# A change to a kernel

A Trainium2 kernel in raw Bass. Each change is traced through the code before it is run; then its result is given, and at the end why.

## The inputs

From the reference program:

~~~python
kernel_name = 'mk_metaformer_d1_conv_nhwc256_r4_3808c6'
~~~

The reference program's inputs, by name, type and shape:

~~~text
x: float32 [4, 32, 32, 64]
L0_conv_ln_g: float32 [64]
L0_conv_ln_b: float32 [64]
L0_conv_in_proj_w: float32 [256, 64]
L0_conv_conv_w: float32 [128, 4]
L0_conv_conv_b: float32 [128]
L0_conv_x_proj_w: float32 [36, 128]
L0_conv_dt_proj_w: float32 [128, 4]
L0_conv_dt_proj_b: float32 [128]
L0_conv_A_log: float32 [128, 16]
L0_conv_D: float32 [128]
L0_conv_out_proj_w: float32 [64, 128]
L0_conv_proj_w: float32 [64, 64]
L0_conv_proj_b: float32 [64]
L0_conv_skip_scale: float32 [1]
L0_ffn_gate_w: float32 [64, 8]
L0_ffn_gate_b: float32 [8]
L0_ffn_w1: float32 [8, 64, 256]
L0_ffn_b1: float32 [8, 256]
L0_ffn_w2: float32 [8, 256, 64]
L0_ffn_b2: float32 [8, 64]
~~~

## The kernel

This version passes the check below. Parts that the changes do not touch are left out, as marked.

~~~python
from contextlib import ExitStack
import concourse.bass as bass
from concourse import mybir
ALU = mybir.AluOpType
ACT = mybir.ActivationFunctionType
AX = mybir.AxisListType.X
F32 = mybir.dt.float32
BF16 = mybir.dt.bfloat16
I32 = mybir.dt.int32
P = 128
B, H, W, C = 4, 32, 32, 64
L = H * W
T = L // P
# ... lines 14 to 17 left out
HALF = 512
E, F = 8, 256
CAP = (B * L * 5 // 4 + E - 1) // E
ET = CAP // P
LN_C_EPS, LN_EPS = 1e-6, 1e-5
R_RES, R_PRB, R_ID, ROW = C, 2 * C, 2 * C + 1, 2 * C + 2
UNITS = [(b, 0, T) for b in range(B - 1)] + [(B - 1, 0, T // 2), (B - 1, T // 2, T // 2)]
# ... lines 25 to 31 stand in the diff
    def __init__(self, eng, sem, turn, steps):
        self.eng, self.sem, self.base, self.steps, self.n = eng, sem, turn * steps, steps, 0
    def __call__(self, ins):
        self.n += 1
        assert self.n <= self.steps
        ins.then_inc(self.sem, 1)
        self.eng.wait_ge(self.sem, self.base + self.n)
    def end(self):
        assert self.n == self.steps, (self.n, self.steps)
def metaformer_layer(nc, x, ln_g, ln_b, in_proj_w, conv_w, conv_b, x_proj_w, dt_proj_w, dt_proj_b, A_log,
                     D, out_proj_w, proj_w, proj_b, skip_scale, gate_w, gate_b, w1, b1, w2, b2, out):
    x_dram = x.rearrange("b h w c -> (b h w) c").rearrange("(b t p) c -> b p t c", b=B, p=P)
    out_rows = out.rearrange("b h w c -> (b h w) c")
    out_dram = out_rows.rearrange("(b t p) c -> b p t c", b=B, p=P)
    slots_dram = nc.dram_tensor("slots", (E * CAP, ROW), F32, kind="Internal").ap()
    bc_rows = nc.dram_tensor("bc_rows", (B, 2 * N, L), F32, kind="Internal").ap()
    with ExitStack() as ctx:
        def sb(name, shape, dt=F32):
            return ctx.enter_context(nc.sbuf_tensor(name, shape, dt))
        def sem(name):
            return ctx.enter_context(nc.semaphore(name))
        Bp = ctx.enter_context(nc.psum_tensor("Bp", [P, L], F32))
        Cp = ctx.enter_context(nc.psum_tensor("Cp", [P, L], F32))
        Yp = ctx.enter_context(nc.psum_tensor("Yp", [P, L], F32))
        M0 = ctx.enter_context(nc.psum_tensor("M0", [P, HALF], F32))
        M1 = ctx.enter_context(nc.psum_tensor("M1", [P, HALF], F32))
        ident = sb("ident", [P, P])
        tri = sb("tri", [P, P], BF16)
        ones = sb("ones", [P, P], BF16)
# ... lines 61 to 73 stand in the diff
        cb = sb("cb", [P, 1])
        xbc = sb("xbc", [2 * N, P])
        xdt = sb("xdt", [R, P])
        dtw = sb("dtw", [P, R])
# ... lines 78 to 85 left out
        gfold = sb("gfold", [C, C + 1])
        skcol = sb("skcol", [P, 1])
        cen = sb("cen", [C, C])
        sk = sb("sk", [C, C])
# ... lines 90 to 96 stand in the diff
        b1c = sb("b1c", [P, 2 * E])
        b2s = sb("b2s", [P, E, C])
        tapA = sb("tapA", [P, P])
        tapB = sb("tapB", [P, P])
# ... lines 101 to 106 left out
        PW = sb("PW", [C + 1, C])
        xs_in = sb("xs_in", [P, B, T, C])
# ... lines 109 to 111 left out
        du = sb("du", [P, 2, L])
        bcs = sb("bcs", [P, 2, L])
        fs = sb("fs", [P, 6, B * T])
        fz = sb("fz", [P, B, T, C])
        xnT = sb("xnT", [P, 3, L + 3])
        small = sb("small", [P, L], mybir.dt.uint8)
        tabs = sb("tabs", [P, L])
        trel = sb("trel", [P, L])
        te = sb("te", [P, L])
        dA = sb("dA", [P, 3, L])
        h = sb("h", [P, 3, L])
        prod = sb("prod", [P, 4, L])
        csb = sb("csb", [P, CSLOTS, L])
# ... lines 125 to 148 stand in the diff
            for d in dims:
                size *= d
            flat = buf[:, :, :].rearrange("p a l -> p (a l)")[:, start:start + size]
            names = "abcd"[:len(dims)]
# ... lines 153 to 158 left out
        squares = within(prod, 0, B * T, C)
        rows4 = within(h, 0, 4, ET, ROW)
        rows3 = within(csb, 0, 3, ET, ROW)
# ... lines 162 to 168 left out
        fin = within(dA, 2 * L, ET, C).bitcast(I32)
        x_first, x_rest = sem("x_first"), sem("x_rest")
        w_first, w_in, late_in = sem("w_first"), sem("w_in"), sem("late_in")
        pool_const, pool_init = sem("pool_const"), sem("pool_init")
        taps_done = sem("taps_done")
        bc_stored = sem("bc_stored")
        b_in = [sem(f"b_in{i}") for i in range(CSLOTS)]
        c_in = [sem(f"c_in{i}") for i in range(CSLOTS)]
        conv_tr, conv_ev, w_fold, w_tr, w_ev, w_mm, w_ready, aneg_done, a_exp = map(
            sem, "conv_tr conv_ev w_fold w_tr w_ev w_mm w_ready aneg_done a_exp".split())
        n_sum, n_mean, n_xm, n_sq, n_var, n_rstd, n_z = map(sem, "n_sum n_mean n_xm n_sq n_var n_rstd n_z".split())
        (f_tr, f_top, f_mx, f_xcr, f_mz, f_zr, f_silu, f_gate, f_bc, f_row, f_dt, f_am, f_abs, f_exp, f_one, f_ln, f_sq, f_less, f_high, f_pick, f_delta, f_du) = map(sem, (
             "f_tr f_top f_mx f_xcr f_mz f_zr f_silu f_gate f_bc f_row "
# ... lines 182 to 190 stand in the diff
        e_zero, e_tr, e_xT, e_up, e_h0, e_h1, e_dn, e_y, e_yo, e_dve, e_diff = map(sem, (
            "e_zero e_tr e_xT e_up e_h0 e_h1 e_dn e_y e_yo e_dve e_diff").split())
        def at(buf, b):
            return buf[:, b % 2, :]
        def at_half(buf, b, q):
            return buf[:, b % 2, q * HALF:(q + 1) * HALF]
        def at_tiles(buf, b):
            return buf[:, bass.ds(b, 1), :, :].rearrange("p b t c -> p (b t) c")
        def over(col, n):
            return col.unsqueeze(2).broadcast_to([P, col.shape[1], n])
        def first(b):
            return isinstance(b, int) and b == 0
        def last(v):
            return v == V - 1
        def span(v):
            return slice(UNITS[v][1] * P, (UNITS[v][1] + UNITS[v][2]) * P)
        def halves(v):
            return [q for q in range(2) if UNITS[v][1] <= 4 * q < UNITS[v][1] + UNITS[v][2]]
        def quads(v):
# ... lines 210 to 215 stand in the diff
        def bank(f, stage, q):
            if stage == "norm":
                return (M0, M1)[q][:, :]
            if stage == "rows":
                return (M1 if first(f) and q == 0 else M0)[:, :]
            if not first(f):
                return (M1 if (stage, q) == ("conv", 0) else M0)[:, :]
# ... lines 223 to 225 left out
        def _(sp):
            sp.dma_start(xs_in[:, 0], x_dram[0]).then_inc(x_first, 16)
            for dst, src in ((wi[:, :, :], in_proj_w.rearrange("(h p) c -> p h c", p=P)), (cw[:, :], conv_w),
                             (gcol[:, :], ln_g.unsqueeze(1)), (bcol[:, :], ln_b.unsqueeze(1)),
                             (cb[:, :], conv_b.unsqueeze(1))):
                sp.dma_start(dst, src).then_inc(w_first, 16)
# ... lines 232 to 239 left out
            sp.dma_start(xs_in[:, 1:B], x_dram[1:B].rearrange("b p t c -> p b t c")).then_inc(x_rest, 16)
            for dst, src in ((w1s[0:C, :, :], w1.rearrange("e c f -> c e f")),
                             (w2s[:, :, :, :], w2.rearrange("e (h f) c -> f e h c", h=2)),
                             (b2s[:, :, :], b2.unsqueeze(0).broadcast_to([P, E, C]))):
                sp.dma_start(dst, src).then_inc(late_in, 16)
            def store_rows(s):
                sp.wait_ge(f_row, 2 * s + 2)
                sp.dma_start(bc_rows[s], bcs[0:2 * N, s % 2, :]).then_inc(bc_stored, 16)
            def bring_B(v, n):
                k, b, c = N * v + n, UNITS[v][0], span(v)
                if k >= CSLOTS:
                    sp.wait_ge(s_mul, k - CSLOTS + 1)
                sp.dma_start(bsb[:, k % CSLOTS, c], bc_rows[b, n:n + 1, c].broadcast_to([P, c.stop - c.start])
                             ).then_inc(b_in[k % CSLOTS], 16)
            def bring_C(v, n):
                k, b, c = N * v + n, UNITS[v][0], span(v)
                if k >= CSLOTS:
# ... lines 257 to 262 stand in the diff
                bring_B(v, 0)
                bring_B(v, 1)
                for n in range(N):
                    bring_C(v, n)
                    if n + 2 < N:
# ... lines 268 to 273 stand in the diff
                             ).then_inc(e_in[e], 16)
        @block.gpsimd
        def _(pool):
            po = nc.gpsimd
            po.memset(ident[:, :], 0.0).then_inc(pool_init, 1)
            po.memset(tri[:, :], 1.0).then_inc(pool_init, 1)
# ... lines 280 to 294 stand in the diff
            pool.wait_ge(pool_init, 3)
            pool.wait_ge(fill_done, 1)
            po.affine_select(out=ident[:, :], in_=ident[:, :], compare_op=ALU.not_equal, fill=1.0, base=0,
                             pattern=[[-1, P]], channel_multiplier=1)
            po.iota(fill[:, R_ID:R_ID + 1].bitcast(I32), pattern=[[0, 1]], base=NOWHERE,
# ... lines 300 to 306 stand in the diff
            pool.wait_ge(fill_done, 2)
            po.dma_start(slots_dram.rearrange("(k p) r -> p k r", p=P),
                         fill[:, :].unsqueeze(1).broadcast_to([P, E * ET, ROW])).then_inc(b_sent, 16)
            def input_norm(k, b0, b1):
# ... lines 311 to 313 left out
                po.tensor_tensor(fs[:, 1, c], fs[:, 0, c], invC[:, 0:m], ALU.mult).then_inc(n_mean, 1)
                pool.wait_ge(n_mean, k + 1)
                po.tensor_tensor(z, xin, over(fs[:, 1, c], C), ALU.subtract).then_inc(n_xm, 1)
                pool.wait_ge(n_var, k + 1)
                link = Chain(pool, n_rstd, k, 3)
                link(po.tensor_tensor(fs[:, 3, c], fs[:, 2, c], in_scale[:, 0:m], ALU.mult))
                link(po.tensor_tensor(fs[:, 4, c], fs[:, 3, c], in_eps[:, 0:m], ALU.add))
                link(po.tensor_tensor(fs[:, 5, c], fs[:, 4, c], mhalf[:, 0:m], ALU.pow))
                link.end()
                po.tensor_tensor(z, z, over(fs[:, 5, c], C), ALU.mult).then_inc(n_z, 1)
            def scan(v, n):
# ... lines 325 to 329 left out
                po.tensor_tensor(prod[:, k % 4, c], h[:, k % 3, c], csb[:, k % CSLOTS, c], ALU.mult).then_inc(s_pP, 1)
            def front(f, n):
                if n == 13:
                    pool.wait_ge(f_ln, f + 1)
                    po.tensor_tensor(tabs[:, :], yt_free[:, :], tabs[:, :], ALU.subtract).then_inc(f_less, 1)
# ... lines 335 to 378 stand in the diff
                for k in range(ET):
                    po.indirect_dma_start(out_rows, bass.IndirectOffsetOnAxis(
                        ap=xe[e][:, k, R_ID:R_ID + 1].bitcast(I32), axis=0), yo[:, e % 2, k, :], None,
                        bounds_check=B * L - 1, oob_is_err=False).then_inc(e_out[e % 2], 16)
# ... lines 383 to 385 left out
        def _(act):
            ac = nc.scalar
            def act_set():
                ac.preload_act_table_set("natural_log_exp_and_others")
            def front(f, n):
                if n == 0:
                    if first(f):
                        act.wait_ge(w_first, 16 * 5)
                    for q in range(2):
                        act.wait_ge(f_tr, 2 * f + q + 1)
                        ac.activation(xnT[0:C, f % 3, 3 + q * HALF:3 + (q + 1) * HALF], bank(f, "norm", q)[0:C], ACT.Identity,
                                      bias=bcol[:, :], scale=gcol[:, :])
                        ac.activation(xnT[C:P, f % 3, 2 + q * HALF:2 + (q + 1) * HALF], bank(f, "norm", q)[0:C],
                                      ACT.Identity, bias=bcol[:, :], scale=gcol[:, :]).then_inc(f_top, 1)
                if first(f):
                    if n in (3, 4):
                        q = n - 3
                        act.wait_ge(f_mx, q + 1)
                        ins = ac.activation(u[:, 0, HB[q]], bank(f, "conv", q), ACT.Silu, bias=cb[:, :])
                        if q == 1:
                            ins.then_inc(f_silu, 1)
                    if n in (5, 6):
                        q = n - 5
                        act.wait_ge(f_mz, q + 1)
                        ins = ac.activation(sz[:, 0, HB[q]], bank(f, "gate", q), ACT.Silu)
# ... lines 411 to 414 left out
                else:
# ... lines 416 to 427 left out
                    if n == 7:
                        act.drain()
                        ac.activation(at(u, f), at(u, f), ACT.Silu).then_inc(f_silu, 1)
                        ac.activation(at(sz, f), at(sz, f), ACT.Silu).then_inc(f_gate, 1)
                        act_set()
                for q in range(2):
                    if n == (BC_ALONE if first(f) else 8 + q):
# ... lines 435 to 437 left out
                        ac.activation(bcs[:, f % 2, HB[q]], bank(f, "rows", q), ACT.Copy).then_inc(f_row, 1)
                if first(f) and n in (10, 11):
                    act.wait_ge(f_dt, n - 9)
                    ac.activation(tabs[:, HB[n - 10]], bank(f, "step", n - 10), ACT.Abs,
                                  bias=dtb[:, :]).then_inc(f_abs, 1)
                if first(f) and n == 11:
                    act.drain()
                    ac.activation(at(du, f), tabs[:, :], ACT.Exp, scale=-1.0).then_inc(f_exp, 1)
# ... lines 446 to 452 stand in the diff
                    ac.activation(tabs[:, HB[q]], bank(f, "step", q), ACT.Abs, bias=dtb[:, :])
                    ac.activation(trel[:, HB[q]], bank(f, "step", q), ACT.Relu, bias=dtb[:, :]).then_inc(f_am, 1)
                if not first(f) and n == 11:
                    act.drain()
                    if f >= 2:
                        act.wait_ge(s_mul, 16 * (f - 1))
                    ac.activation(at(du, f), tabs[:, :], ACT.Exp, scale=-1.0)
                    act.drain()
                    ac.activation(yt_free[:, :], at(du, f), ACT.Copy, bias=1.0)
                if not first(f) and n == 12:
# ... lines 463 to 469 stand in the diff
                    act.wait_ge(s_scan, k - 2)
                ac.activation(dA[:, k % 3, c], delta[:, c], ACT.Exp, scale=aneg[:, n:n + 1]).then_inc(s_dA, 1)
            def carry(n):
                k = N * CARRY + n
                act.wait_ge(s_scan, k + 1)
                ac.activation(hl[:, n:n + 1], h[:, k % 3, HALF - 1:HALF], ACT.Copy).then_inc(s_hl, 1)
            def inverse_root(o, nt):
                ac.activation(bs[:, o + 1, 0:nt], bs[:, o, 0:nt], ACT.Ln, scale=1.0 / C, bias=eps5[:, 0:1])
                act.drain()
                return ac.activation(bs[:, o + 2, 0:nt], bs[:, o + 1, 0:nt], ACT.Exp, scale=-0.5)
            def back(v, n):
                nt = UNITS[v][2]
                if n == 2:
                    act.wait_ge(b_op, v + 1)
                    ac.activation(sq[:, 0:nt, :], tiles(M0[:, 0:nt * C], C, nt), ACT.Square).then_inc(b_sq, 1)
                    if not last(v):
                        ac.activation(y2[:, 0:nt, :], tiles(M0[:, 0:nt * C], C, nt), ACT.Copy).then_inc(b_y2, 1)
# ... lines 487 to 492 stand in the diff
                    ac.activation(bT[:, HB[q]], M1[0:C + 1, :], ACT.Copy).then_inc(b_n2T, 1)
                if n in (8, 9) and n - 8 < nt // 4:
                    q = n - 8
                    act.wait_ge(b_tr3, quads(v) + q + 1)
                    ac.activation(bT[0:C, HB[q]], M1[0:C, :], ACT.Copy).then_inc(b_h3T, 1)
# ... lines 498 to 512 stand in the diff
                ac.activation(squares[:, b0 * T:b1 * T, :], fz[:, b0:b1].rearrange("p b t c -> p (b t) c"),
                              ACT.Square).then_inc(n_sq, 1)
            input_norm(0, 0, 1)
            for n in range(8):
                front(0, n)
            act.wait_ge(w_in, 16 * 13)
            ac.activation(aneg[:, :], alog[:, :], ACT.Exp).then_inc(a_exp, 1)
            input_norm(1, 1, B)
# ... lines 521 to 523 left out
            for v in range(V):
                act.wait_ge(f_delta, UNITS[v][0] + 1)
# ... lines 526 to 548 left out
            for e in range(E):
# ... lines 550 to 554 left out
                ac.activation(h1[:, e % 2, :], Yp[:, 0:CAP], ACT.Relu,
                              bias=b1c[:, 2 * e + 1:2 * e + 2]).then_inc(e_h1, 1)
# ... lines 557 to 559 left out
        def _(pe):
            te_ = nc.tensor
            idn = ident[:, :]
# ... lines 563 to 582 left out
            def front(f, n):
                if n == 0:
# ... lines 585 to 590 left out
                    for q in range(2):
                        for t in range(4):
                            ins = te_.transpose(bank(f, "norm", q)[0:C, t * P:(t + 1) * P], fz[:, f, 4 * q + t, :],
# ... lines 594 to 622 left out
                if n in (9, 10):
# ... lines 624 to 626 left out
                    else:
                        if q == 0:
                            pe.wait_ge(f_row, 2 * f + 2)
                        else:
                            pe.wait_ge(f_am, 2 * f - 1)
                    te_.matmul(bank(f, "step", q), wdt[:, :], at_half(u, f, q), start=True, stop=True).then_inc(f_dt, 1)
            def add_state(v, n):
                k, b = N * v + n, UNITS[v][0]
                if n == 0:
                    pe.wait_ge(b_yg, v)
                    pe.wait_ge(f_silu, b + 1)
                    for q in halves(v):
                        te_.matmul(Yp[:, HB[q]], diagD[:, :], at_half(u, b, q), start=True, stop=False,
                                   skip_group_check=True)
                pe.wait_ge(s_pP, k + 1)
                for q in halves(v):
                    ins = te_.matmul(Yp[:, HB[q]], idn, prod[:, k % 4, HB[q]], start=False, stop=(n == 15),
                                     skip_group_check=True)
                ins.then_inc(s_sum, 1)
            def back(v, n):
# ... lines 647 to 652 stand in the diff
                                   stop=False, skip_group_check=True)
                    pe.wait_ge(b_yg, v + 1)
                    for t in range(nt):
                        tok = (t0 + t) * P
                        ins = te_.matmul(M0[:, t * C:(t + 1) * C], yt[:, tok:tok + P], woT[:, :], start=False,
                                         stop=(t == nt - 1), skip_group_check=True)
                    ins.then_inc(b_op, 1)
                if n in (4, 5) and n - 4 < nq:
                    q = n - 4
                    if q == 0:
                        pe.wait_ge(b_n2, v + 1)
                    else:
                        pe.wait_ge(b_n2T, quads(v) + 1)
                    for t in range(4):
                        ins = te_.transpose(M1[0:C + 1, t * P:(t + 1) * P], n2[:, 4 * q + t, :], idn)
                    ins.then_inc(b_tr, 1)
                if n == 6:
                    pe.wait_ge(b_n2T, quads(v + 1))
                    for t in range(nt):
                        ins = te_.matmul(M1[:, t * C:(t + 1) * C], bT[:, t * P:(t + 1) * P], PW[:, :], start=True, stop=True)
                    ins.then_inc(b_pr, 1)
                if n in (8, 9) and n - 8 < nq:
                    q = n - 8
                    if q == 0:
                        pe.wait_ge(b_t1, v + 1)
# ... lines 678 to 684 stand in the diff
                    pe.wait_ge(b_h3T, quads(v + 1))
# ... lines 686 to 700 stand in the diff
            pe.wait_ge(w_fold, 1)
            other_weights()
            weight_products()
            for n in (9, 10, 8):
                front(0, n)
            for v in range(V):
                for n in range(16):
                    if v + 1 < B:
# ... lines 709 to 722 left out
            def turn(e):
# ... lines 724 to 726 left out
                for k in range(ET):
                    ins = te_.transpose(Bp[0:C, k * P:(k + 1) * P], xe[e][:, k, 0:C], idn)
                ins.then_inc(e_tr, 1)
            def up(e):
                pe.wait_ge(e_xT, e + 1)
                for k, dst in enumerate((Cp, Yp)):
                    if e:
                        pe.wait_ge((e_h0, e_h1)[k], e)
                    for c in (slice(0, HALF), slice(HALF, CAP)):
                        ins = te_.matmul(dst[:, c], w1s[:, e, k * P:(k + 1) * P], xT[:, e % 2, c], start=True,
                                         stop=True)
                    ins.then_inc(e_up, 1)
            def down(e):
# ... lines 740 to 743 left out
                for k in range(ET):
                    for i, hid in enumerate((h0, h1)):
                        ins = te_.matmul((M0, M1)[e % 2][:, k * C:(k + 1) * C], hid[:, e % 2, k * P:(k + 1) * P],
# ... lines 747 to 764 left out
        def _(dve):
            ve = nc.vector
            X = mybir.AxisListType.X
            def input_sum(k, c):
                dve.wait_ge((x_first, x_rest)[k], 16)
                ve.reduce_sum(fs[:, 0, c], xs_in[:, :, :, :].rearrange("p b t c -> p (b t) c")[:, c, :],
                              X).then_inc(n_sum, 1)
            def input_squares(k, c):
                dve.wait_ge(n_sq, k + 1)
                ve.reduce_sum(fs[:, 2, c], squares[:, c, :], X).then_inc(n_var, 1)
            def front(f, n):
                if n == 14:
                    if first(f):
                        dve.wait_ge(f_ln, 1)
# ... lines 779 to 786 stand in the diff
                    dve.wait_ge(f_high, f + 1)
                    if not first(f):
                        dve.wait_ge(s_dA, 16 * f)
                    ve.tensor_tensor(delta[:, :], trel[:, :], tabs[:, :], ALU.subtract).then_inc(f_delta, 1)
                    dve.wait_ge(f_delta, f + 1)
                    ve.tensor_tensor(Cp[:, :], delta[:, :], at(u, f), ALU.mult).then_inc(f_du, 1)
            def drive(v, n):
# ... lines 794 to 797 left out
                ve.tensor_tensor(Bp[:, :], Cp[:, :], bsb[:, k % CSLOTS, :], ALU.mult).then_inc(s_mul, 1)
# ... lines 799 to 823 left out
            def back(v, n):
                b, t0, nt = UNITS[v]
                c = span(v)
                if n == 0:
                    dve.wait_ge(s_sum, 16 * v + 16)
                    dve.wait_ge(f_gate, b + 1)
                    ve.tensor_tensor(yt[:, c], Yp[:, c], sz[:, b % 2, c], ALU.mult).then_inc(b_yg, 1)
                if n == 2:
                    dve.wait_ge(b_sq, v + 1)
                    ve.reduce_sum(bs[:, 0, 0:nt], sq[:, 0:nt, :], X).then_inc(b_var, 1)
                if n == 3 and last(v):
                    dve.wait_ge(b_rs, v + 1)
                    ve.tensor_tensor(n2[:, 0:nt, 0:C], tiles(M0[:, 0:nt * C], C, nt), over(bs[:, 2, 0:nt], C),
# ... lines 837 to 898 stand in the diff
            dve.wait_ge(w_first, 16 * 5)
            for k in range(TAPS):
                ins = ve.tensor_scalar(taps[:, k, :], wi[:, 0, :], cw[:, k:k + 1], None, ALU.mult)
            ins.then_inc(taps_done, 1)
            input_squares(0, one)
            dve.wait_ge(conv_tr, 1)
            for dst, src in ((tapA[:, :], Cp[:, 0:128]), (tapB[:, :], Cp[:, 128:256]), (wzT[:, :], Cp[0:C, 256:384])):
                ins = ve.tensor_copy(dst, src)
            ins.then_inc(conv_ev, 1)
            dve.wait_ge(w_in, 16 * 13)
            dve.wait_ge(pool_const, 1)
            ve.tensor_scalar(gfold[:, 0:C], ident[0:C, 0:C], gcol[:, :], None, ALU.mult)
            ve.tensor_copy(gfold[:, C:C + 1], bcol[:, :])
            ve.tensor_scalar(diagD[:, :], ident[:, :], Dcol[:, :], None, ALU.mult)
            ve.tensor_scalar(cgw[:, 0:C], ident[0:C, 0:C], -1.0 / C, None, ALU.add)
            ve.tensor_scalar(cen[:, :], ident[0:C, 0:C], -1.0 / C, None, ALU.add).then_inc(w_fold, 1)
            dve.wait_ge(w_fold, 1)
            ve.tensor_scalar(sk[:, :], cen[:, :], skcol[0:C, :], None, ALU.mult)
            input_sum(1, rest_of_x)
            dve.wait_ge(w_tr, 1)
            for dst, src in ((bcT[:, :, :], Bp[:, 384:416].unsqueeze(1).broadcast_to([P, 4, 2 * N])), (dtwT[:, :], Bp[0:R, 512:640]),
                             (pwT[:, :], Bp[0:C, 704:768]), (b1c[:, :], Bp[:, 768:784])):
                ins = ve.tensor_copy(dst, src)
            ins.then_inc(w_ev, 1)
# ... lines 923 to 929 stand in the diff
            for q in range(2):
                dve.wait_ge(f_abs, q + 1)
                ve.tensor_scalar(trel[:, HB[q]], bank(0, "step", q), dtb[:, :], 0.0, ALU.add, ALU.max)
            input_squares(1, rest_of_x)
            dve.wait_ge(f_exp, 1)
            ve.tensor_scalar(h[:, 0, :], at(du, 0), 1.0, None, ALU.add).then_inc(f_one, 1)
            dve.wait_ge(f_one, 1)
            ve.tensor_scalar(h[:, 1, :], h[:, 0, :], -1.0, None, ALU.add)
            ve.tensor_tensor(trel[:, :], trel[:, :], at(du, 0), ALU.add).then_inc(f_high, 1)
# ... lines 939 to 941 left out
            for v in range(V):
                dve.wait_ge(f_du, UNITS[v][0] + 1)
# ... lines 944 to 957 left out
            for e in range(E):
                link = Chain(dve, e_dve, e, 4)
# ... lines 960 to 999 left out
~~~

## The check

Each version is built for the chip and then run in the instruction-level simulator with its race detector on. The run must end, and the outputs must be finite and agree with the reference within bounds. A version can fail by a data race, a semaphore race, a deadlock, NaN or inf, wrong values, a read of memory that it has not written, or a refusal by the build. The simulator fills memory that was never written with NaN and refuses most reads of bytes that still belong to an earlier tile.

## Change 1, to the kernel above

~~~diff
--- before.py
+++ after.py
@@ -25,7 +25,6 @@
 V = len(UNITS)
 CARRY = V - 2
 NOWHERE = 1 << 20
-CG_W = C + E
 BC_ALONE = 16
 CSLOTS = 4
 class Chain:
@@ -61,13 +60,12 @@
         revc = sb("revc", [P, T, E])
         revi = sb("revi", [P, T, E], I32)
         ids = sb("ids", [P, B, T], I32)
-        resets = sb("resets", [P, E, T + 1])
         mhalf = sb("mhalf", [P, B * T])
         invC = sb("invC", [P, B * T])
-        zero = sb("zero", [P, T], I32)
         in_scale = sb("in_scale", [P, B * T])
         in_eps = sb("in_eps", [P, B * T])
         eps5 = sb("eps5", [P, T])
+        edge = sb("edge", [P, 1])
         gcol = sb("gcol", [C, 1])
         bcol = sb("bcol", [C, 1])
         cw = sb("cw", [P, TAPS])
@@ -90,7 +88,8 @@
         diagD = sb("diagD", [P, P])
         gw = sb("gw", [C, E])
         gb = sb("gb", [P, E])
-        cgw = sb("cgw", [C, CG_W])
+        cgw = sb("cgw", [C, C])
+        ggw = sb("ggw", [C, E])
         w1s = sb("w1s", [P, E, F])
         w2s = sb("w2s", [P, E, 2, C])
         b1r = sb("b1r", [2 * E, P])
@@ -125,24 +124,19 @@
         bsb = sb("bsb", [P, CSLOTS, L])
         yt = sb("yt", [P, L])
         yt_free = yt
-        bs = sb("bs", [P, 28, T])
+        bs = sb("bs", [P, 25, T])
         y2 = sb("y2", [P, T, C])
         sq = sb("sq", [P, T, C])
-        cg = sb("cg", [P, T, CG_W])
+        cg = sb("cg", [P, T, C])
         hl = sb("hl", [P, N])
         n2 = sb("n2", [P, T, C + 1])
         bT = sb("bT", [C + 1, L])
-        rows = sb("rows", [P, T, ROW])
-        lgm = sb("lgm", [P, T, E])
-        lgb = sb("lgb", [P, T, E])
+        rows_ = sb("rows_", [P, 2, T, ROW])
         ld = sb("ld", [P, T, E])
         lex = sb("lex", [P, T, E])
-        lrev = sb("lrev", [P, T, E])
-        lpo = sb("lpo", [P, T, E])
-        oh = sb("oh", [P, E, T + 1], BF16)
-        before = sb("before", [P, E, T + 1], BF16)
-        chosen = sb("chosen", [P, T], I32)
-        slot = sb("slot", [P, T], I32)
+        oh = sb("oh", [P, E, T], BF16)
+        earlier = sb("earlier", [P, E, T], BF16)
+        slot = sb("slot", [P, 2, T], I32)
         fill = sb("fill", [P, ROW])
         def within(buf, start, *dims):
             size = 1
@@ -182,9 +176,10 @@
              "f_dt f_am f_abs f_exp f_one f_ln f_sq f_less f_high f_pick f_delta f_du").split())
         s_mul, s_dA, s_scan, s_pP, s_sum, s_hl = map(sem, "s_mul s_dA s_scan s_pP s_sum s_hl".split())
         (b_yg, b_op, b_sq, b_y2, b_var, b_rs, b_n2, b_tr, b_n2T, b_pr, b_t1, b_tr3, b_h3T, b_lg, b_cg, b_var3, b_rs3,
-         b_lgb, b_h3, b_ld, b_ex, b_oh, b_pos, b_idx, b_dve, b_dve2, b_dve3, b_res, b_sent) = map(sem, (
+         b_lgt, b_h3, b_ld, b_ex, b_oh, b_base, b_acc, b_pos, b_prb, b_ids, b_idx, b_dve, b_dve2, b_dve3, b_res,
+         b_sent) = map(sem, (
              "b_yg b_op b_sq b_y2 b_var b_rs b_n2 b_tr b_n2T b_pr b_t1 b_tr3 b_h3T b_lg b_cg b_var3 b_rs3 "
-             "b_lgb b_h3 b_ld b_ex b_oh b_pos b_idx b_dve b_dve2 b_dve3 b_res b_sent").split())
+             "b_lgt b_h3 b_ld b_ex b_oh b_base b_acc b_pos b_prb b_ids b_idx b_dve b_dve2 b_dve3 b_res b_sent").split())
         fill_done = sem("fill_done")
         e_in = [sem(f"e_in{e}") for e in range(E)]
         e_out = [sem(f"e_out{i}") for i in range(2)]
@@ -210,6 +205,12 @@
             return sum(UNITS[i][2] // 4 for i in range(v))
         def sent(v):
             return 16 + 16 * sum(UNITS[i][2] for i in range(v))
+        def rows(v):
+            return rows_[:, v % 2]
+        def work(i, nt):
+            return M0[:, i * T * E:i * T * E + nt * E].rearrange("p (t e) -> p t e", e=E)
+        def column(i, nt):
+            return M0[:, 6 * T * E + i * T:6 * T * E + i * T + nt]
         def tiles(psum, n, k=T):
             return psum.rearrange("p (t c) -> p t c", t=k)[:, :, 0:n]
         HB = [slice(0, HALF), slice(HALF, L)]
@@ -257,6 +258,10 @@
                     sp.wait_ge(s_pP, k - CSLOTS + 1)
                 sp.dma_start(csb[:, k % CSLOTS, c], bc_rows[b, N + n:N + n + 1, c].broadcast_to([P, c.stop - c.start])
                              ).then_inc(c_in[k % CSLOTS], 16)
+            def store_residual(v):
+                b, t0, nt = UNITS[v]
+                sp.wait_ge(b_t1, v + 1)
+                sp.dma_start(out_dram[b, :, t0:t0 + nt, :], rows(v)[:, 0:nt, R_RES:R_RES + C]).then_inc(b_res, 16)
             store_rows(0)
             for v in range(V):
                 sp.wait_ge(bc_stored, 16 * (UNITS[v][0] + 1))
@@ -268,6 +273,9 @@
                         bring_B(v, n + 2)
                     if n == 12 and v + 1 < B:
                         store_rows(v + 1)
+                    if n == 11 and v:
+                        store_residual(v - 1)
+            store_residual(V - 1)
             sp.wait_ge(b_sent, sent(V))
             for e in range(E):
                 sp.dma_start(xe[e], slots_dram[e * CAP:(e + 1) * CAP, :].rearrange("(k p) r -> p k r", p=P)
@@ -280,15 +288,14 @@
             po.memset(ones[:, :], 1.0)
             po.memset(mhalf[:, :], -0.5)
             po.memset(invC[:, :], 1.0 / C)
-            po.memset(zero[:, :], 0)
+            po.memset(edge[:, :], 255.0)
+            po.memset(earlier[:, :, :], 0.0)
             po.memset(in_scale[:, :], (1.0 + LN_EPS) / C)
             po.memset(in_eps[:, :], LN_C_EPS * LN_EPS)
             po.memset(eps5[:, :], LN_EPS)
-            po.memset(resets[:, :, :], 1.0)
             po.memset(last1[:, :], 0.0)
             po.memset(n2[:, :, C:C + 1], 1.0)
             po.memset(xnT[:, :, 0:3], 0.0)
-            po.memset(oh[:, :, 0:1], 0.0)
             po.memset(fill[:, :], 0.0).then_inc(fill_done, 1)
             po.iota(revi[:, :, :], pattern=[[0, T], [-1, E]], base=E, channel_multiplier=0)
             po.iota(ids[:, :, :], pattern=[[L, B], [P, T]], base=0, channel_multiplier=1).then_inc(pool_init, 1)
@@ -300,7 +307,6 @@
                     channel_multiplier=0).then_inc(fill_done, 1)
             po.affine_select(out=tri[:, :], in_=tri[:, :], compare_op=ALU.is_gt, fill=0.0, base=0,
                              pattern=[[1, P]], channel_multiplier=-1)
-            po.memset(resets[:, :, 0:1], 0.0)
             po.memset(last1[:, C:C + 1], 1.0)
             po.tensor_copy(revc[:, :, :], revi[:, :, :]).then_inc(pool_const, 1)
             pool.wait_ge(pool_const, 1)
@@ -335,44 +341,42 @@
                     po.tensor_tensor(trel[:, :], trel[:, :], at(du, f), ALU.add).then_inc(f_high, 1)
             def back(v, n):
                 b, t0, nt = UNITS[v]
-                if n == 4 and not last(v):
-                    pool.wait_ge(b_y2, v + 1)
-                    pool.wait_ge(b_rs, v + 1)
-                    po.tensor_tensor(n2[:, 0:nt, 0:C], y2[:, 0:nt, :], over(bs[:, 2, 0:nt], C), ALU.mult).then_inc(b_n2, 1)
-                if n == 13 and not last(v):
-                    pool.wait_ge(b_cg, quads(v + 1))
-                    pool.wait_ge(b_rs3, v + 1)
-                    po.tensor_tensor(lgm[:, 0:nt, :], cg[:, 0:nt, C:CG_W], over(bs[:, 12, 0:nt], E), ALU.mult)
-                    pool.drain()
-                    po.tensor_tensor(lgb[:, 0:nt, :], lgm[:, 0:nt, :], gb[:, :].unsqueeze(1).broadcast_to([P, nt, E]),
-                                     ALU.add).then_inc(b_lgb, 1)
-                if n == 14 and not last(v):
-                    po.tensor_copy(rows[:, 0:nt, R_ID:R_ID + 1].bitcast(I32), ids[:, b, t0:t0 + nt].unsqueeze(2))
-                    po.tensor_tensor(rows[:, 0:nt, 0:C], cg[:, 0:nt, 0:C], over(bs[:, 12, 0:nt], C),
-                                     ALU.mult).then_inc(b_h3, 1)
-                if n == 16:
-                    pool.wait_ge(b_idx, v + 1)
-                    po.tensor_tensor(slot[:, 0:nt], chosen[:, 0:nt], zero[:, 0:nt], ALU.add)
-                    pool.wait_ge(b_h3, v + 1)
-                    pool.drain()
-                    for t in range(nt):
-                        po.indirect_dma_start(slots_dram[:, :], bass.IndirectOffsetOnAxis(ap=slot[:, t:t + 1], axis=0),
-                                              rows[:, t, :], None, bounds_check=last_slot,
-                                              oob_is_err=False).then_inc(b_sent, 16)
-                    po.dma_start(out_dram[b, :, t0:t0 + nt, :], rows[:, 0:nt, R_RES:R_RES + C]).then_inc(b_res, 16)
+                if n == 13:
+                    if v:
+                        m = UNITS[v - 1][2]
+                        pool.wait_ge(b_pos, v)
+                        po.tensor_tensor(earlier[:, :, 0:m], earlier[:, :, 0:m], oh[:, :, 0:m], ALU.add).then_inc(b_acc, 1)
+                    if v >= 2:
+                        pool.wait_ge(b_sent, sent(v - 1))
+                    po.tensor_copy(rows(v)[:, 0:nt, R_ID:R_ID + 1].bitcast(I32),
+                                   ids[:, b, t0:t0 + nt].unsqueeze(2)).then_inc(b_ids, 1)
+            def scatter(v, t0, t1):
+                if t0 == 0:
+                    pool.wait_ge(b_sent, sent(v))
+                pool.wait_ge(b_idx, v + 1)
+                pool.wait_ge(b_h3, v + 1)
+                pool.wait_ge(b_prb, v + 1)
+                pool.wait_ge(b_ids, v + 1)
+                for t in range(t0, t1):
+                    po.indirect_dma_start(slots_dram[:, :], bass.IndirectOffsetOnAxis(ap=slot[:, v % 2, t:t + 1], axis=0),
+                                          rows(v)[:, t, :], None, bounds_check=last_slot,
+                                          oob_is_err=False).then_inc(b_sent, 16)
             last_slot = po.to_reg(E * CAP - 1)
             input_norm(0, 0, 1)
             input_norm(1, 1, B)
             for v in range(V):
                 for n in range(16):
+                    if v >= 2 and n < UNITS[v - 2][2] // 2:
+                        scatter(v - 2, 2 * n, 2 * n + 2)
                     if v:
                         back(v - 1, n)
                     if v + 1 < B:
                         front(v + 1, n)
                     scan(v, n)
-                if v:
-                    back(v - 1, 16)
-            back(V - 1, 16)
+            scatter(V - 2, 0, UNITS[V - 2][2])
+            for n in range(16):
+                back(V - 1, n)
+            scatter(V - 1, 0, UNITS[V - 1][2])
             pool.wait_ge(b_res, 16 * V)
             for e in range(E):
                 pool.wait_ge(e_yo, e + 1)
@@ -446,7 +450,9 @@
                 if first(f) and n == 12:
                     act.wait_ge(f_one, 1)
                     ac.activation(tabs[:, :], h[:, 0, :], ACT.Ln).then_inc(f_ln, 1)
-                    ac.activation(te[:, :], at(du, f), ACT.Square, scale=0.5 ** 0.5).then_inc(f_sq, 1)
+                    ac.activation(te[:, :], at(du, f), ACT.Square, scale=0.5 ** 0.5)
+                    ac.activation(small[:, :], at(du, f), ACT.Relu, scale=-255.0 * 1024.0,
+                                  bias=edge[:, :]).then_inc(f_sq, 1)
                 if not first(f) and n in (10, 11):
                     q = n - 10
                     act.wait_ge(f_dt, 2 * f + q + 1)
@@ -463,7 +469,9 @@
                     act.drain()
                     ac.activation(tabs[:, :], yt_free[:, :], ACT.Ln)
                     ac.activation(yt_free[:, :], yt_free[:, :], ACT.Copy, bias=-1.0).then_inc(f_ln, 1)
-                    ac.activation(te[:, :], at(du, f), ACT.Square, scale=0.5 ** 0.5).then_inc(f_sq, 1)
+                    ac.activation(te[:, :], at(du, f), ACT.Square, scale=0.5 ** 0.5)
+                    ac.activation(small[:, :], at(du, f), ACT.Relu, scale=-255.0 * 1024.0,
+                                  bias=edge[:, :]).then_inc(f_sq, 1)
             def decay(v, n):
                 k, c = N * v + n, span(v)
                 if k >= 3:
@@ -487,6 +495,11 @@
                 if n == 3:
                     act.wait_ge(b_var, v + 1)
                     inverse_root(0, nt).then_inc(b_rs, 1)
+                    if not last(v):
+                        act.drain()
+                        for t in range(nt):
+                            ins = ac.activation(n2[:, t, 0:C], y2[:, t, :], ACT.Copy, scale=bs[:, 2, t:t + 1])
+                        ins.then_inc(b_n2, 1)
                 if n in (5, 6) and n - 5 < nt // 4:
                     q = n - 5
                     act.wait_ge(b_tr, quads(v) + q + 1)
@@ -498,15 +511,25 @@
                 if n in (10, 11) and n - 10 < nt // 4:
                     q = n - 10
                     act.wait_ge(b_lg, quads(v) + q + 1)
-                    src = tiles(M1[:, 0:4 * CG_W], CG_W, 4)
-                    ac.activation(sq[:, 4 * q:4 * q + 4, :], src[:, :, 0:C], ACT.Square)
+                    src = tiles(M1[:, 0:4 * C], C, 4)
+                    ac.activation(sq[:, 4 * q:4 * q + 4, :], src, ACT.Square)
                     ac.activation(cg[:, 4 * q:4 * q + 4, :], src, ACT.Copy).then_inc(b_cg, 1)
                 if n == 13:
                     act.wait_ge(b_var3, v + 1)
                     inverse_root(10, nt).then_inc(b_rs3, 1)
+                    if not last(v):
+                        act.drain()
+                        if v >= 2:
+                            act.wait_ge(b_sent, sent(v - 1))
+                        for t in range(nt):
+                            ins = ac.activation(rows(v)[:, t, 0:C], cg[:, t, :], ACT.Copy, scale=bs[:, 12, t:t + 1])
+                        ins.then_inc(b_h3, 1)
                 if n == 15:
                     act.wait_ge(b_ld, v + 1)
                     ac.activation(lex[:, 0:nt, :], ld[:, 0:nt, :], ACT.Exp).then_inc(b_ex, 1)
+                    act.wait_ge(b_oh, v + 1)
+                    ac.activation(bs[:, 23, 0:nt], bs[:, 21, 0:nt], ACT.Copy, scale=-float(CAP),
+                                  bias=float(E * CAP)).then_inc(b_base, 1)
             ac.preload_act_table(ACT.Silu)
             def input_norm(k, b0, b1):
                 act.wait_ge(n_xm, k + 1)
@@ -647,6 +670,8 @@
                 b, t0, nt = UNITS[v]
                 nq = nt // 4
                 if n == 1:
+                    if v:
+                        pe.wait_ge(b_idx, v)
                     for t in range(nt):
                         tok = 3 + (t0 + t) * P
                         te_.matmul(M0[:, t * C:(t + 1) * C], xnT[0:C, b % 3, tok:tok + P], sk[:, :], start=(t == 0),
@@ -678,7 +703,7 @@
                     else:
                         pe.wait_ge(b_h3T, quads(v) + 1)
                     for t in range(4):
-                        ins = te_.transpose(M1[0:C, t * P:(t + 1) * P], rows[:, 4 * q + t, R_RES:R_RES + C], idn)
+                        ins = te_.transpose(M1[0:C, t * P:(t + 1) * P], rows(v)[:, 4 * q + t, R_RES:R_RES + C], idn)
                     ins.then_inc(b_tr3, 1)
                 if n in (10, 11) and n - 10 < nq:
                     q = n - 10
@@ -686,15 +711,31 @@
                     if q == 1:
                         pe.wait_ge(b_cg, quads(v) + 1)
                     for t in range(4):
-                        ins = te_.matmul(M1[:, t * CG_W:(t + 1) * CG_W], bT[0:C, (4 * q + t) * P:(4 * q + t + 1) * P],
+                        ins = te_.matmul(M1[:, t * C:(t + 1) * C], bT[0:C, (4 * q + t) * P:(4 * q + t + 1) * P],
                                          cgw[:, :], start=True, stop=True)
                     ins.then_inc(b_lg, 1)
+                if n == 12:
+                    if v + 2 < B:
+                        pe.wait_ge(f_am, 2 * (v + 2))
+                    for t in range(nt):
+                        ins = te_.matmul(M0[:, t * E:(t + 1) * E], bT[0:C, t * P:(t + 1) * P], ggw[:, :], start=True,
+                                         stop=True)
+                    ins.then_inc(b_lgt, 1)
                 if n == 15:
                     pe.wait_ge(b_oh, v + 1)
-                    te_.matmul(M1[:, T * E:2 * T * E], tri[:, :], oh[:, :, 1:T + 1], start=True, stop=False,
-                               skip_group_check=True)
-                    te_.matmul(M1[:, T * E:2 * T * E], ones[:, :], before[:, :, 0:T], start=False, stop=True,
-                               skip_group_check=True).then_inc(b_pos, 1)
+                    rank = M1[:, T * E:2 * T * E].rearrange("p (e t) -> p e t", e=E)
+                    te_.matmul(rank[:, :, 0:nt], tri[:, :], oh[:, :, 0:nt], start=True, stop=False, skip_group_check=True)
+                    for t in range(nt - 1):
+                        ins = te_.matmul(rank[:, :, t + 1:nt], ones[:, :],
+                                         oh[:, :, t:t + 1].broadcast_to([P, E, nt - 1 - t]), start=False,
+                                         stop=(v == 0 and t == nt - 2), skip_group_check=True)
+                    if v:
+                        pe.wait_ge(b_acc, v)
+                        for t in range(T):
+                            ins = te_.matmul(rank[:, :, 0:nt], ones[:, :],
+                                             earlier[:, :, t:t + 1].broadcast_to([P, E, nt]), start=False,
+                                             stop=(t == T - 1), skip_group_check=True)
+                    ins.then_inc(b_pos, 1)
             conv_weights()
             for n in range(7):
                 front(0, n)
@@ -779,8 +820,6 @@
                         ve.tensor_tensor(tabs[:, :], h[:, 1, :], tabs[:, :], ALU.subtract).then_inc(f_less, 1)
                     dve.wait_ge(f_less, f + 1)
                     dve.wait_ge(f_sq, f + 1)
-                    ve.tensor_scalar(small[:, :], at(du, f), 2.0 ** -10, None, ALU.is_lt)
-                    dve.drain()
                     ve.copy_predicated(tabs[:, :], small[:, :], te[:, :]).then_inc(f_pick, 1)
                 if n == 15:
                     dve.wait_ge(f_pick, f + 1)
@@ -837,62 +876,51 @@
                                      ALU.mult).then_inc(b_n2, 1)
                 if n == 7:
                     dve.wait_ge(b_pr, v + 1)
-                    dve.wait_ge(b_sent, sent(v))
-                    if v:
-                        dve.wait_ge(b_res, 16 * v)
-                    ve.tensor_tensor(rows[:, 0:nt, R_RES:R_RES + C], tiles(M1[:, 0:nt * C], C, nt),
+                    if v >= 2:
+                        dve.wait_ge(b_sent, sent(v - 1))
+                        dve.wait_ge(b_res, 16 * (v - 1))
+                    ve.tensor_tensor(rows(v)[:, 0:nt, R_RES:R_RES + C], tiles(M1[:, 0:nt * C], C, nt),
                                      xs_in[:, b, t0:t0 + nt, :], ALU.add).then_inc(b_t1, 1)
                 if n == 12:
                     dve.wait_ge(b_cg, quads(v + 1))
                     ve.reduce_sum(bs[:, 10, 0:nt], sq[:, 0:nt, :], X).then_inc(b_var3, 1)
-                if n == 13 and v == CARRY:
-                    ve.memset(oh[:, :, nt + 1:T + 1], 0.0)
+                if n == 13:
+                    link = Chain(dve, b_dve, v, 3)
+                    dve.wait_ge(b_lgt, v + 1)
+                    dve.wait_ge(b_rs3, v + 1)
+                    link(ve.tensor_tensor(work(1, nt), work(0, nt), over(bs[:, 12, 0:nt], E), ALU.mult))
+                    link(ve.tensor_tensor(work(2, nt), work(1, nt), gb[:, :].unsqueeze(1).broadcast_to([P, nt, E]), ALU.add))
+                    link(ve.tensor_reduce(bs[:, 20, 0:nt], work(2, nt), X, ALU.max))
+                    link.end()
+                    ve.tensor_tensor(work(3, nt), work(2, nt), over(bs[:, 20, 0:nt], E), ALU.is_equal)
+                    ve.tensor_tensor(ld[:, 0:nt, :], work(2, nt), over(bs[:, 20, 0:nt], E), ALU.subtract).then_inc(b_ld, 1)
                 if n == 14:
+                    link = Chain(dve, b_dve2, v, 2)
+                    dve.wait_ge(b_ld, v + 1)
+                    link(ve.tensor_tensor(work(4, nt), work(3, nt), revc[:, 0:nt, :], ALU.mult))
+                    link(ve.tensor_reduce(bs[:, 21, 0:nt], work(4, nt), X, ALU.max))
+                    link.end()
+                    if v:
+                        dve.wait_ge(b_acc, v)
+                    ve.tensor_tensor(oh[:, :, 0:nt].rearrange("p e t -> p t e"), work(4, nt),
+                                     over(bs[:, 21, 0:nt], E), ALU.is_equal).then_inc(b_oh, 1)
                     if last(v):
-                        dve.wait_ge(b_rs3, v + 1)
-                        ve.tensor_tensor(lgm[:, 0:nt, :], cg[:, 0:nt, C:CG_W], over(bs[:, 12, 0:nt], E), ALU.mult)
-                        dve.drain()
-                        ve.tensor_tensor(lgb[:, 0:nt, :], lgm[:, 0:nt, :], gb[:, :].unsqueeze(1).broadcast_to([P, nt, E]),
-                                         ALU.add).then_inc(b_lgb, 1)
-                    link = Chain(dve, b_dve, v, 3)
-                    dve.wait_ge(b_lgb, v + 1)
-                    link(ve.tensor_reduce(bs[:, 20, 0:nt], lgb[:, 0:nt, :], X, ALU.max))
-                    ve.tensor_tensor(ld[:, 0:nt, :], lgb[:, 0:nt, :], over(bs[:, 20, 0:nt], E), ALU.subtract).then_inc(b_ld, 1)
-                    dve.wait_ge(b_ld, v + 1)
-                    link(ve.scalar_tensor_tensor(lrev[:, 0:nt, :], ld[:, 0:nt, :], 0.0, revc[:, 0:nt, :], ALU.is_equal,
-                                                 ALU.mult))
-                    link(ve.tensor_reduce(bs[:, 21, 0:nt], lrev[:, 0:nt, :], X, ALU.max))
-                    link.end()
-                    link = Chain(dve, b_dve2, v, 2)
-                    link(ve.tensor_tensor(oh[:, :, 1:nt + 1].rearrange("p e t -> p t e"), lrev[:, 0:nt, :],
-                                          over(bs[:, 21, 0:nt], E), ALU.is_equal))
-                    ve.tensor_tensor_scan(before[:, :, :].rearrange("p e t -> p (e t)"),
-                                          resets[:, :, :].rearrange("p e t -> p (e t)"),
-                                          oh[:, :, :].rearrange("p e t -> p (e t)"), 0.0, ALU.mult,
-                                          ALU.add).then_inc(b_oh, 1)
-                    dve.wait_ge(b_oh, v + 1)
-                    link(ve.tensor_copy(oh[:, :, 0:1], before[:, :, T:T + 1]))
-                    link.end()
-                    if last(v):
-                        ve.tensor_tensor(rows[:, 0:nt, 0:C], cg[:, 0:nt, 0:C], over(bs[:, 12, 0:nt], C),
+                        ve.tensor_tensor(rows(v)[:, 0:nt, 0:C], cg[:, 0:nt, :], over(bs[:, 12, 0:nt], C),
                                          ALU.mult).then_inc(b_h3, 1)
                 if n == 15:
+                    link = Chain(dve, b_dve3, v, 5)
                     dve.wait_ge(b_ex, v + 1)
-                    link = Chain(dve, b_dve3, v, 7)
                     link(ve.reduce_sum(bs[:, 22, 0:nt], lex[:, 0:nt, :], X))
-                    link(ve.reciprocal(rows[:, 0:nt, R_PRB:R_PRB + 1], bs[:, 22, 0:nt].unsqueeze(2)))
-                    if last(v):
-                        ve.tensor_copy(rows[:, 0:nt, R_ID:R_ID + 1].bitcast(I32), ids[:, b, t0:t0 + nt].unsqueeze(2))
-                    link(ve.tensor_scalar(bs[:, 23, 0:nt], bs[:, 21, 0:nt], -float(CAP), float(E * CAP), ALU.mult, ALU.add))
+                    ve.reciprocal(rows(v)[:, 0:nt, R_PRB:R_PRB + 1], bs[:, 22, 0:nt].unsqueeze(2)).then_inc(b_prb, 1)
                     dve.wait_ge(b_pos, v + 1)
-                    link(ve.tensor_tensor(lpo[:, 0:nt, :], M1[:, T * E:2 * T * E].rearrange("p (e t) -> p t e", e=E)[:, 0:nt],
-                                          oh[:, :, 1:nt + 1].rearrange("p e t -> p t e"), ALU.mult))
-                    link(ve.reduce_sum(bs[:, 24, 0:nt], lpo[:, 0:nt, :], X))
-                    link(ve.tensor_scalar(bs[:, 25, 0:nt], bs[:, 24, 0:nt], float(CAP), float(2 * E * CAP), ALU.is_ge,
-                                          ALU.mult))
-                    link(ve.tensor_tensor(bs[:, 26, 0:nt], bs[:, 24, 0:nt], bs[:, 23, 0:nt], ALU.add))
+                    link(ve.tensor_tensor(work(5, nt), M1[:, T * E:2 * T * E].rearrange("p (e t) -> p t e", e=E)[:, 0:nt],
+                                          oh[:, :, 0:nt].rearrange("p e t -> p t e"), ALU.mult))
+                    link(ve.reduce_sum(column(0, nt), work(5, nt), X))
+                    link(ve.tensor_scalar(bs[:, 24, 0:nt], column(0, nt), float(CAP), float(2 * E * CAP), ALU.is_ge, ALU.mult))
+                    dve.wait_ge(b_base, v + 1)
+                    link(ve.tensor_tensor(column(1, nt), column(0, nt), bs[:, 23, 0:nt], ALU.add))
                     link.end()
-                    ve.tensor_tensor(chosen[:, 0:nt], bs[:, 26, 0:nt], bs[:, 25, 0:nt], ALU.add).then_inc(b_idx, 1)
+                    ve.tensor_tensor(slot[:, v % 2, 0:nt], column(1, nt), bs[:, 24, 0:nt], ALU.add).then_inc(b_idx, 1)
             one, rest_of_x = slice(0, T), slice(T, B * T)
             ve.memset(w1s[C:P, :, :], 0.0)
             input_sum(0, one)
@@ -923,7 +951,7 @@
             dve.wait_ge(w_mm, 1)
             ve.tensor_copy(wdt[:, :], Bp[:, 0:P])
             ve.tensor_copy(woT[:, :], Bp[:, 640:704])
-            ve.tensor_copy(cgw[:, C:CG_W], Bp[0:C, 848:848 + E])
+            ve.tensor_copy(ggw[:, :], Bp[0:C, 848:848 + E])
             ve.tensor_copy(PW[:, :], Bp[0:C + 1, 784:784 + C]).then_inc(w_ready, 1)
             dve.wait_ge(a_exp, 1)
             ve.tensor_scalar(aneg[:, :], aneg[:, :], -1.0, None, ALU.mult).then_inc(aneg_done, 1)
~~~

### Trace

**1. Diff inventory.**
- Constants: CG_W goes.
- SBUF: resets, zero, lgm, lgb, lrev, lpo, before and chosen go. edge, ggw and earlier arrive. rows_ and slot get two slots, cg shrinks to C, oh to T.
- Semaphores: b_lgb goes. b_lgt, b_base, b_acc, b_prb and b_ids arrive.
- PSUM: work(i) and column(i) lie in M0.
- SP: store_residual, incrementing b_res.
- Pool: memsets of edge and earlier; back(13) with accumulation and ids; scatter delayed two turns.
- ACT: the uint8 mask, n2, h3, the base and the C-wide cg.
- PE: b_idx wait at n=1, logits at n=12, a new rank sum at n=15.
- DVE: gate arithmetic in M0, waits at n=7, chains of 3, 2 and 5 steps.

**2. Shapes and PSUM operands.** V=5 and nt=8,8,8,4,4. The last work slice ends at column 384 and column(1) at 400, inside the 512 of M0. Every DVE gate instruction has at most one PSUM input: work(5) pairs M1 with oh in SBUF, column(1) pairs column(0) with bs. PSUM writes are fp32. Pool touches only SBUF and DRAM. Legal.

**3. Mask.** Is Relu(255 − 255·1024·x) into uint8 equal to x < 2^-10? It is zero above the edge and at most 255 below. Just below the edge it may round to 0, where either logarithm formula is close. te is written beside it and read by the same copy_predicated, so small now shares te's hazards. edge is memset before pool_const, and DVE waits for pool_const before it produces f_one for ACT. No fault.

**4. M0 at n=12.** Front f=v+2 runs beside back(v). Its step banks are released by f_am: f=1 gives 2, f=2 gives 4, f=3 gives 6. `pe.wait_ge(f_am, 2 * (v + 2))` asks 4 for v=0 and 6 for v=1. For v=2 and above there is no such front, and back's own M0 reads at n=2,3 precede b_h3T through b_n2 and b_tr. bT is complete by the b_h3T wait at n=10. ggw is written before w_ready.

**5. M0 afterwards.** The next back is held by `pe.wait_ge(b_idx, v)`. front(3,0) also writes M0, in turn 2, after back(0,15). Its waits are in lines left out. That same front writes M1, which the old rank read also used, but the deciding line is not visible, so no verdict rests on it.

**6. Rank sum.** start=True on rank[0:nt] overwrites and sets the bits; the later matmuls add onto set columns. v=0: tile t's ones-product reaches columns t+1..7. v=1: Pool waits b_pos≥1 and adds oh into earlier, b_acc=1. DVE waits b_acc≥1 before rewriting oh, and PE waits b_acc≥1 before reading earlier. v=4: m=4, the first four columns are added, and b_pos≥4 covers the last reader. earlier's first contents are the zero memset. Counts stay exact in bf16.

**7. ACT work.** n2 follows act.drain() after bs row 2, and y2 was written earlier on ACT. h3 follows a drain too. The last unit keeps DVE forms for both. b_base waits b_oh, which follows bs row 21. The previous read of row 23 is earlier on DVE than that b_oh. Each wait has an increment ahead of it, in the same turn for b_lgt(12), b_ld(13), b_acc(13), b_oh(14), DVE's b_pos(15), b_base(15). No cycle appears.

**8. rows and slot reuse.** rows(2) reuses slot 0. DVE, ACT and Pool each wait sent(v−1): for v=2 that is 16+128=144. Scatter(0) is issued in turn 2, back(2) runs in turn 3. Could scatter(1)'s increments meet 144 early? Scatter(1) starts with `pool.wait_ge(b_sent, sent(v))`, also 144, so none of its increments exists before scatter(0) has landed. The b_sent counter is clean. slot's rewrite lies behind the DVE wait at n=7.

**9. b_res, same question.** Previously Pool's one store per unit was matched by `dve.wait_ge(b_res, 16 * v)`, covering every store issued so far. Now SP executes
`sp.wait_ge(b_t1, v + 1)` and then the store with `.then_inc(b_res, 16)`, with no b_res wait on SP. DVE waits `b_res, 16 * (v - 1)` only when v≥2.
- v=0: b_t1=1, and SP issues store 0 in turn 1 at n=11.
- v=1: no b_res wait on DVE, b_t1=2, and SP issues store 1 in turn 2 at n=11.
- v=2: DVE waits b_res≥16 in turn 3, wanting store 0.

Is store 0 complete before store 1 is issued? The SP waits between them are on s_mul, s_pP, f_row, bc_stored and b_t1. None derives from b_res in a printed line, and b_t1=2 comes from a DVE instruction that did not wait for store 0. So both stores may be in flight, each adding up to 16 to one counter. The Trainium skill's DMA page states that completion is not FIFO per issuing engine, and that two in-flight DMAs sharing one semaphore can let a wait pass before the first has fully landed. The value 16 can be, for instance, 8 from each.

**10. Later trips.** v=3 waits ≥32. By then b_t1=3 shows only b_res≥16 on DVE, and stores 1 and 2 may be outstanding together. v=4 waits ≥48 in the same way. The wait guards DVE's rewrite of rows(v) R_RES, which the old store reads, so memory reuse depends on it. Pool's final `b_res, 16 * V` is a full total and safe. In likely timing store 0 ends a whole turn before store 1, so values would be right; the ambiguity is in ordering alone.

**11. Space.** rows_ adds 4160 bytes; the removals return about 1.7 KB. Many allocations are left out, so no total can be formed.

**12. Weighing.** The gate data flow, rank and M0 handover close on printed lines, apart from the unseen front(3,0) wait. The b_res wait does not close: it can be met by increments of either of two unordered stores, while the neighbouring b_sent has exactly the line that prevents this. Because that ambiguity depends on ordering, not on observed timing, a race detector is expected to report it in back(2,7). Forecast: a semaphore race on b_res, with less weight on a pass if the detector treats SP's stores as ordered.

Verdict before the run: it fails with a semaphore race (chance of passing: 32 in 100).

### Result

The version passed the check. It also gave the right result on a Trainium2 chip.

## Why change 1 passed

A near version failed with a data race:

~~~text
PsumBankConflict: PSUM bank conflict (core 0): DVE READ(M0) and the earlier Activation READ(M0) both use PSUM bank 6, partitions 0-31, and nothing orders them: the earlier instruction is Activation instruction #126 and engine DVE is only synchronized with Activation instructions through #117.
Prior Instruction I-1248 : ACT Activation wait:S[b_ld]>=1 out=[dt.float32@lex_set:[[64, 128], [1, 64]]] in=[dt.float32@M0_set+192:[[512, 128], [1, 64]], 0, 1, 0] func=ActivationFunctionType.Exp  update:S[b_ex]++1
[cut]
~~~

From that version to this one (the hunks that bear on the fault; 2 others are left out):

~~~diff
--- before.py
+++ after.py
@@ -133,4 +133,5 @@
         bT = sb("bT", [C + 1, L])
         rows_ = sb("rows_", [P, 2, T, ROW])
+        ld = sb("ld", [P, T, E])
         lex = sb("lex", [P, T, E])
         oh = sb("oh", [P, E, T], BF16)
@@ -523,5 +527,5 @@
                 if n == 15:
                     act.wait_ge(b_ld, v + 1)
-                    ac.activation(lex[:, 0:nt, :], work(3, nt), ACT.Exp).then_inc(b_ex, 1)
+                    ac.activation(lex[:, 0:nt, :], ld[:, 0:nt, :], ACT.Exp).then_inc(b_ex, 1)
                     act.wait_ge(b_oh, v + 1)
                     ac.activation(bs[:, 23, 0:nt], bs[:, 21, 0:nt], ACT.Copy, scale=-float(CAP),
@@ -887,9 +893,10 @@
                     link(ve.tensor_reduce(bs[:, 20, 0:nt], work(2, nt), X, ALU.max))
                     link.end()
-                    ve.tensor_tensor(work(3, nt), work(2, nt), over(bs[:, 20, 0:nt], E), ALU.subtract).then_inc(b_ld, 1)
+                    ve.tensor_tensor(work(3, nt), work(2, nt), over(bs[:, 20, 0:nt], E), ALU.is_equal)
+                    ve.tensor_tensor(ld[:, 0:nt, :], work(2, nt), over(bs[:, 20, 0:nt], E), ALU.subtract).then_inc(b_ld, 1)
                 if n == 14:
                     link = Chain(dve, b_dve2, v, 2)
                     dve.wait_ge(b_ld, v + 1)
-                    link(ve.scalar_tensor_tensor(work(4, nt), work(3, nt), 0.0, revc[:, 0:nt, :], ALU.is_equal, ALU.mult))
+                    link(ve.tensor_tensor(work(4, nt), work(3, nt), revc[:, 0:nt, :], ALU.mult))
                     link(ve.tensor_reduce(bs[:, 21, 0:nt], work(4, nt), X, ALU.max))
                     link.end()
~~~

`work(0)` to `work(5)` and both columns lie in M0, one 2 KiB bank. No two engines may touch it unordered, reads included.

The near version put the logit differences in `work(3, nt)`, and ACT read them there with `Exp` after `b_ld`. The message's `M0_set+192` is `work(3)`. DVE released ACT with `b_ld` and went on reading M0 for `work(4, nt)`, with nothing tying it to that Exp: hence "DVE READ(M0) and the earlier Activation READ(M0)".

This version writes `ld[:, 0:nt, :]` in SBUF, ACT reads `ld`, and of the gate's own instructions only DVE's touch M0 between `b_lgt` and `b_idx`. The is_equal mask stays in `work(3)` for DVE alone. ACT's earlier M0 reads are closed by `b_rs3`, and the step reads by PE's `f_am` wait before `b_lgt`. The rule comes from the message and from the PSUM page, which counts read against read as a collision. So the near version would likely do harm on a chip too (not run).

The trace in hindsight. Step 9 went wrong. It said of SP's waits "None derives from b_res" and concluded that store 0 and store 1 may both be in flight. It did not follow the loads issued between them.

After store 0, SP issues many `bring_B` loads. Before store 1 it waits on `s_mul` for multiplies that use them (their `b_in` waits are likely in lines left out). By the DMA page, each engine's semaphore increment lands only after all its earlier writes. Store and load both have 128 as outermost dimension, so both use 16 engines. A completed later load therefore implies that store 0 has landed, so 16 on `b_res` is not a mix. That is an inference from the page. The pass shows only that the checker did not object.

Step 10 repeated the mistake: its "stores 1 and 2 may be outstanding together" overlooks the same loads and `s_mul` waits between those stores, and "v=4 waits ≥48 in the same way" falls with it. Step 12 then turned a page hazard into an expected report. Step 7 checked that `b_ld` is incremented but never asked which memory ACT reads after it. `ld` being SBUF was the deciding fact, and no step closed it.

To carry over. When DVE scratch moves into a PSUM bank, list every operand another engine reads or writes between the release and DVE's next access to that bank, and see that it lies outside that bank or is waited for. Before calling a shared DMA semaphore ambiguous, check whether a completed later DMA on the same queue and the same engines already proves that the earlier one landed.
